# A change to a kernel

A Trainium2 kernel in raw Bass. Each change is traced through the code before it is run; then its result is given, and at the end why.

## The inputs

The reference program's inputs, by name, type and shape:

~~~text
x: float32 [16, 512, 128]
adj: int32 [16, 512, 512]
L0_gnn_W_msg: float32 [128, 128]
L0_gnn_W_upd: float32 [128, 128]
L0_gnn_bias: float32 [128]
L0_ffn_Wq_pk: float32 [128, 1024]
L0_ffn_pk_keys: float32 [2, 128, 8, 64]
L0_ffn_Wq: float32 [128, 1024]
L0_ffn_keys_table: float32 [131072, 128]
L0_ffn_values_table: float32 [131072, 128]
L0_ffn_Wo: float32 [1024, 128]
~~~

## The kernel

This version passes the check below. Parts that the changes do not touch are left out, as marked.

~~~python
from concourse import bass, mybir
from concourse.alu_op_type import AluOpType as ALU
F32 = mybir.dt.float32
BF16 = mybir.dt.bfloat16
U32 = mybir.dt.uint32
I32 = mybir.dt.int32
ACT = mybir.ActivationFunctionType
AX = mybir.AxisListType
P = 128
B, N, D = 16, 512, 128
T = N // P
H = 8
SIDES, NKEYS, DKEY = 2, 128, 64
TOPK = 16
ROWS = NKEYS * NKEYS
GH = H - 1
DENSE = H - 1
SLOTS = GH * T
TOKENS = P // TOPK
# ... lines 20 to 23 left out
HALF_PASSES = NKEYS // 2
PASSES = 2 * HALF_PASSES
# ... lines 26 to 41 stand in the diff
GROUPS = []
for _i in range(TOPK):
# ... lines 44 to 49 left out
LOWEST = -3.4e38
EPS = 1e-5
SCALE = float(D) ** -0.5
def buf(h):
    return 2 if h == GH - 1 else h % 2
def got_no(n):
# ... lines 56 to 65 stand in the diff
    def pb(name):
        return nc.alloc_psum_tensor(name, [P, 512], F32)
    sem = nc.alloc_semaphore
# ... lines 69 to 75 left out
    wo_sb = sb("wo_sb", [P, H, D])
    ident = sb("ident", [P, P])
    ident_b = sb("ident_b", [P, P], BF16)
    mask = sb("mask", [P, N])
    group_of = sb("group_of", [P, GATHERS])
    token_of = sb("token_of", [P, TOKENS])
    band_mask = sb("band_mask", [P, PER_BAND, BAND])
    iota_i = sb("iota_i", [P, NKEYS], I32)
# ... lines 84 to 90 stand in the diff
    sd = sb("sd", [P, T])
    rstd = sb("rstd", [P, T])
# ... lines 93 to 98 left out
    x2 = sb("x2", [P, T, D])
# ... lines 100 to 109 left out
    place = sb("place", [P, T, TOPK], U32)
# ... lines 111 to 118 left out
    qT = [sb(f"qT{i}", [P, N]) for i in range(3)]
    got = [sb(f"got{i}", [P, GATHERS, 2 * D]) for i in range(3)]
    kv = sb("kv", [P, T, 2 * D])
    keyT = sb("keyT", [P, N])
# ... lines 123 to 127 left out
    probT = sb("probT", [P, N])
    headT = sb("headT", [P, P])
    acc = sb("acc", [P, T, D])
    fin = sb("fin", [P, T, D])
# ... lines 132 to 134 left out
    top_f_d = sb("top_f_d", [P, 2, SIDES, TOPK])
# ... lines 136 to 139 left out
    best_d = sb("best_d", [P, 2, TOPK])
    gap_d = sb("gap_d", [P, 2, TOPK])
# ... lines 142 to 148 stand in the diff
    expo = [sb(f"expo{i}", [P, 4, NKEYS]) for i in range(2)]
    wide = [sb(f"wide{i}", [P, 4, NKEYS]) for i in range(2)]
    wideT = [sb(f"wideT{i}", [P, 4 * P]) for i in range(2)]
# ... lines 152 to 157 stand in the diff
    probT_ps = pb("probT_ps")
    const_ps = pb("const_ps")
    dense_ps = pb("dense_ps")
    wideT_ps = pb("wideT_ps")
# ... lines 162 to 167 stand in the diff
    iota_ps = const_ps[:, 16:16 + NCAND]
    cand_row = const_ps[:, 128:128 + 2 * NCAND].rearrange("p (t c) -> p t c", t=2)
    count_ps = const_ps[:, 256:512].rearrange("p (t k) -> p t k", t=2)
    fold_ps = [score_ps, probT_ps]
    gnn_loaded, keys_loaded, heads_loaded = sem("gnn_loaded"), sem("keys_loaded"), sem("heads_loaded")
    x_loaded, adj_loaded, out_stored = sem("x_loaded"), sem("adj_loaded"), sem("out_stored")
    tab_loaded = [sem(f"tab_loaded{i}") for i in range(2)]
    zeroed, consts = sem("zeroed"), sem("consts")
    fold_ready, fold_copied, ones_ready = sem("fold_ready"), sem("fold_copied"), sem("ones_ready")
    x_used, adj_cast = sem("x_used"), sem("adj_cast")
    var_ready, sd_ready = sem("var_ready"), sem("sd_ready")
    xn_ready, xnT_ready, xnT_copied = sem("xn_ready"), sem("xnT_ready"), sem("xnT_copied")
    hu_ready, hu_copied, msg_ready = sem("hu_ready"), sem("hu_copied"), sem("msg_ready")
    q_ready, q_copied = sem("q_ready"), sem("q_copied")
    sim_ready, sim_copied, sim_used = sem("sim_ready"), sem("sim_copied"), sem("sim_used")
    gap_ready, wexp_ready, rows_ready = sem("gap_ready"), sem("wexp_ready"), sem("rows_ready")
    lifted_ready, moved_ready, spread_ready = sem("lifted_ready"), sem("moved_ready"), sem("spread_ready")
    gathered = [sem(f"gathered{t}") for t in range(T)]
    gathered_end = [sem(f"gathered_end{i}") for i in range(PER_BAND)]
    combined, kv_copied = sem("combined"), sem("kv_copied")
    keyT_ready, keyT_copied = sem("keyT_ready"), sem("keyT_copied")
    scored, neg_ready, prob_ready = sem("scored"), sem("neg_ready"), sem("prob_ready")
    probT_ready, probT_copied = sem("probT_ready"), sem("probT_copied")
    headT_ready, headT_copied = sem("headT_ready"), sem("headT_copied")
    projected, added = sem("projected"), sem("added")
    fin_ready, fin_free = sem("fin_ready"), sem("fin_free")
    sim_d_ready, sim_d_copied = sem("sim_d_ready"), sem("sim_d_copied")
    q_d_ready, q_d_copied = sem("q_d_ready"), sem("q_d_copied")
    gap_d_ready, wexp_d_ready, z_ready, shift_ready = (
        sem("gap_d_ready"), sem("wexp_d_ready"), sem("z_ready"), sem("shift_ready"))
    hits_ready, sum_ready, sum_taken = sem("hits_ready"), sem("sum_ready"), sem("sum_taken")
# ... lines 199 to 204 stand in the diff
        return max(n, 0) if isinstance(n, int) else n
    def schedule(eng, first, batch):
        first()
        batch(0, first=True)
# ... lines 209 to 214 left out
    def _(sp):
        def load_x(b):
            sp.dma_start(x_in[:, :, :], x[b].rearrange("(t p) d -> p t d", p=P)).then_inc(x_loaded, 16)
        def load_adj(b):
            sp.dma_start(adj_i[:, :, :], adj[b].rearrange("(t p) j -> p t j", p=P)).then_inc(adj_loaded, 16)
        def store(b):
            sp.wait_ge(fin_ready, (b + 1) * T)
            sp.dma_start(out[b].rearrange("(t p) d -> p t d", p=P), fin[:, :, :]).then_inc(out_stored, 16)
            sp.wait_ge(out_stored, (b + 1) * 16)
            sp.sem_inc(fin_free, 1)
        def load_chunk(b, c, first=False):
            if not (first and c < 2):
                sp.wait_ge(dense_done, b * PASSES + (c - 1) * CHUNK)
            k = (c % (CHUNKS // 2)) * KEYS
            sp.dma_start(tab[c % 2][:, :, :], dense[:, k:k + KEYS, :]).then_inc(tab_loaded[c % 2], 16)
        def first():
            load_x(0)
            sp.dma_start(w_hu[:, 0:D], w_msg).then_inc(gnn_loaded, 16)
            sp.dma_start(w_hu[:, D:2 * D], w_upd).then_inc(gnn_loaded, 16)
            sp.dma_start(bias_all[:, :], bias.partition_broadcast(P)).then_inc(gnn_loaded, 16)
            load_adj(0)
            sp.dma_start(wqpk_sb, wqpk_t).then_inc(keys_loaded, 16)
            sp.dma_start(keys_sb, keys_t).then_inc(keys_loaded, 16)
            sp.dma_start(wq_sb[:, :], wq).then_inc(heads_loaded, 16)
            sp.dma_start(wo_sb[:, :, :], wo.rearrange("(h d) n -> d h n", d=D)).then_inc(heads_loaded, 16)
            sp.sem_inc(fin_free, 1)
            sp.wait_ge(fold_copied, SIDES * H // 4)
        def batch(b, first=False, last=False):
# ... lines 243 to 249 stand in the diff
                    store(b - 1)
                load_chunk(b, c, first)
            if last:
                store(b)
        schedule(sp, first, batch)
    @block.gpsimd
    def _(pool):
        pool.memset(ident[:, :], 0.0).then_inc(zeroed, 1)
        pool.memset(mask[:, :], 0.0).then_inc(zeroed, 1)
        pool.iota(iota_i[:, :], pattern=[[1, NKEYS]], base=0, channel_multiplier=0).then_inc(consts, 1)
# ... lines 260 to 262 left out
        pool.affine_select(out=mask[:, :], in_=mask[:, :], compare_op=ALU.is_ge, fill=LOWEST, base=N - P,
                           pattern=[[-1, N]], channel_multiplier=1).then_inc(consts, 1)
        def first():
            pass
        def batch(b, first=False, last=False):
            for n in range(SLOTS):
                h, t = n // T, n % T
                slot = b * SLOTS + n
                pool.wait_ge(rows_ready, slot + 1)
                pool.sem_inc(held, 1)
                if not (first and n < 3):
                    pool.wait_ge(combined, slot - (got_back(n) - 1))
                    pool.sem_inc(held, 1)
                for c in range(PER_BAND):
                    for g in range(c, GATHERS, PER_BAND):
# ... lines 278 to 281 left out
                        ).then_inc(gathered_end[c] if last and n == SLOTS - 1 else gathered[t], 16)
        schedule(pool, first, batch)
    @block.tensor
    def _(pe):
# ... lines 286 to 301 left out
        def gnn_hu(b):
            pe.wait_ge(xnT_copied, b * 2 + 1)
            for i in range(2):
                for t in (2 * i, 2 * i + 1):
                    last = pe.matmul(front_ps[1 - i][:, (t % 2) * 2 * D:(t % 2 + 1) * 2 * D],
                                     xnT[:, t * P:(t + 1) * P], w_hu[:, :], start=True, stop=True)
                last.then_inc(hu_ready, 1)
        def gnn_msg(b):
            pe.wait_ge(adj_cast, b + 1)
            pe.wait_ge(hu_copied, b * 2 + 2)
            for i in range(2):
                for t in (2 * i, 2 * i + 1):
                    for j in range(T):
                        last = pe.matmul(front_ps[1 - i][:, (t % 2) * 2 * D:(t % 2) * 2 * D + D + 1],
# ... lines 316 to 322 stand in the diff
                pe.wait_ge(sim_d_copied, b * 2 + 1)
            elif h == 4 and not last:
                pe.wait_ge(xnT_copied, b * 2 + 3)
            elif h == 5 and not last:
# ... lines 327 to 333 stand in the diff
                    pe.wait_ge(sim_copied, f * 2)
                for t in (2 * i, 2 * i + 1):
                    last = pe.matmul(front_ps[i][:, (t % 2) * 256:(t % 2 + 1) * 256], x2nT[:, t * P:(t + 1) * P],
                                     w_sim[:, h * 256:(h + 1) * 256], start=True, stop=True)
                last.then_inc(sim_ready, 1)
            pe.wait_ge(sim_copied, f * 2 + 1)
            pe.matmul(front_ps[0][:, :], wq_sb[:, h * D:(h + 1) * D], x2nT[:, :], start=True,
                      stop=True).then_inc(q_ready, 1)
        def front_dense(b, half, f):
            pe.wait_ge(sim_copied, f * 2 + 2)
            pe.wait_ge(xnT_copied, b * 2 + 2)
            for t in (2 * half, 2 * half + 1):
                last = pe.matmul(front_ps[1][:, (t % 2) * 256:(t % 2 + 1) * 256], x2nT[:, t * P:(t + 1) * P],
# ... lines 347 to 361 stand in the diff
            pe.wait_ge(lifted_ready, m + (t0 + nt))
            for q in range(2):
                for u in range(nt):
                    mm = pe.matmul(moved_ps[:, 2 * q + u, :], lifted[:, u, q, :, :].rearrange("p e r -> p (e r)"),
                                   group_of[:, :], start=True, stop=True)
            mm.then_inc(moved_ready, nt)
        def turn(b, k):
# ... lines 369 to 371 left out
            for q in range(4):
                mm = pe.transpose(wideT_ps[:, q * P:(q + 1) * P], wide[k % 2][:, q, :], ident[:, :])
            mm.then_inc(wideT_ready, 1)
        def multiply(b, k):
# ... lines 376 to 380 left out
            if r == 0:
                pe.wait_ge(kv_d_copied, b * 4 + 2 * half)
            pe.wait_ge(wideT_copied, m + 1)
            for u in range(2):
                for v in range(2):
                    mm = pe.matmul(dense_ps[:, v * 2 * D:(v + 1) * 2 * D],
# ... lines 387 to 390 left out
            mm.then_inc(dense_done, 1)
        def passes(b, k0, count, first):
            for k in range(k0, k0 + count):
                if k >= 2:
                    multiply(b, k - 2)
                elif not first:
# ... lines 397 to 424 stand in the diff
            pe.wait_ge(gnn_loaded, 3 * 16)
            transpose_xn(0)
            gnn_hu(0)
# ... lines 428 to 437 left out
            pe.wait_ge(sim_copied, 1)
            pe.matmul(front_ps[0][:, :], wq_sb[:, 0:D], x2nT[:, :], start=True, stop=True).then_inc(q_ready, 1)
# ... lines 440 to 445 left out
            for g in range(4):
                add_hits(0, 0, g)
        def batch(b, first=False, last=False):
            plan = ENDING if last else MIDDLE
            k = 0
            for n in range(SLOTS):
                h, t = n // T, n % T
                slot, s = b * SLOTS + n, b * GH + h
# ... lines 454 to 460 stand in the diff
                        front_dense(b, 1, b * GH + 1)
                    if h == GH - 2 and not last:
# ... lines 463 to 469 stand in the diff
                    multiply(b, PASSES - 1)
                end = last and n == SLOTS - 1
                if not end:
# ... lines 473 to 479 stand in the diff
                        pe.wait_ge(gathered_end[c], BANDS * 16)
                    for j in range(BANDS):
                        g = j * PER_BAND + c
# ... lines 483 to 499 stand in the diff
                if t == 2 and not (last and h == GH - 1):
                    pe.wait_ge(spread_ready, (s + 1) * T + 2)
                    pe.wait_ge(rows_ready, (s + 1) * T + 2)
# ... lines 503 to 533 stand in the diff
    @block.scalar
    def _(act):
        def copy(dst, src, scale=1.0):
            return act.activation(dst, src, ACT.Copy, scale=scale)
        def fold():
            for g in range(SIDES * H // 4):
                act.wait_ge(fold_ready, g + 1)
                copy(w_sim[:, g * 512:(g + 1) * 512], fold_ps[g % 2][:, :]).then_inc(fold_copied, 1)
# ... lines 542 to 544 left out
        def gnn_xnT(b):
            act.wait_ge(xnT_ready, b * 2 + 1)
# ... lines 547 to 553 stand in the diff
                ps = front_ps[1 - i][:, :].rearrange("p (t c) -> p t c", t=2)
                copy(hu[:, 2 * i:2 * i + 2, 0:D], ps[:, :, 0:D])
                copy(hu[:, 2 * i:2 * i + 2, D + 1:], ps[:, :, D:2 * D]).then_inc(hu_copied, 1)
        def gnn_out(b):
            act.wait_ge(xnT_ready, b * 2 + 2)
            copy(x2nT[:, :], front_ps[0][:, :]).then_inc(xnT_copied, 1)
        def front(b, h):
            f = b * GH + h
            for i in range(2):
                act.wait_ge(sim_ready, f * 2 + i + 1)
                act.wait_ge(sim_used, past(f * T + (2 * i - 2)))
                copy(sim[:, 2 * i:2 * i + 2, :], front_ps[i][:, :]).then_inc(sim_copied, 1)
            act.wait_ge(q_ready, f + 1)
            copy(qT[buf(h)][:, :], front_ps[0][:, :], scale=SCALE).then_inc(q_copied, 1)
        def front_dense(b, half):
            act.wait_ge(sim_d_ready, b * 2 + (half + 1))
            copy(sim_d[:, 2 * half:2 * half + 2, :], front_ps[1][:, :]).then_inc(sim_d_copied, 1)
        def query_dense(b):
            act.wait_ge(q_d_ready, b + 1)
            copy(qT_d[:, :], front_ps[0][:, :], scale=SCALE).then_inc(q_d_copied, 1)
        def weights(m, t, nt):
            act.wait_ge(gap_ready, m + (t + nt))
            act.activation(wexp[:, t:t + nt, :], gap[:, t:t + nt, :], ACT.Exp).then_inc(wexp_ready, nt)
        def weights_dense(b, half):
            act.wait_ge(gap_d_ready, b * 2 + (half + 1))
            act.activation(wexp_d[:, :, :], gap_d[:, :, :], ACT.Exp).then_inc(wexp_d_ready, 1)
        def raise_(b, k):
# ... lines 581 to 584 left out
            act.wait_ge(wide_ready, past(m - 1))
            for u in range(2):
                for v in range(2):
                    key = (2 * k + u) % NKEYS
                    last = act.activation(expo[k % 2][:, 2 * u + v, :], sim_d[:, 2 * half + v, 0:NKEYS], ACT.Exp,
                                          bias=shift1[:, 2 * half + v, key:key + 1])
            last.then_inc(expo_ready, 1)
        def take_wideT(b, k):
            m = b * PASSES + k
            act.wait_ge(wideT_ready, m + 1)
            act.wait_ge(dense_done, past(m - 1))
            copy(wideT[k % 2][:, :], wideT_ps[:, :]).then_inc(wideT_copied, 1)
        def take_dense(b, half):
            act.wait_ge(dense_done, b * PASSES + (half + 1) * HALF_PASSES)
            act.wait_ge(z_ready, b * 2 + (half + 1))
            for v in range(2):
                t = 2 * half + v
                copy(kv_d[:, t, :], dense_ps[:, v * 2 * D:(v + 1) * 2 * D],
                     scale=z_inv[:, t:t + 1]).then_inc(kv_d_copied, 1)
        def passes(b, k0, count, first, last):
            for k in range(k0, k0 + count):
# ... lines 606 to 611 left out
                elif not first:
                    take_wideT(b - 1, PASSES - 1)
                if k + 2 < PASSES:
                    raise_(b, k + 2)
# ... lines 616 to 624 stand in the diff
                           scale=-1.0, accum_out=prob_sum[:, :]).then_inc(prob_ready, 1)
        def take_probT(a, t):
            act.wait_ge(probT_ready, a + 1)
            copy(probT[:, 0:(t + 1) * P], probT_ps[:, 0:(t + 1) * P]).then_inc(probT_copied, 1)
# ... lines 629 to 634 stand in the diff
            gnn_adj(0)
            gnn_hu(0)
# ... lines 637 to 640 left out
            front(0, 0)
# ... lines 642 to 647 left out
        def batch(b, first=False, last=False):
            plan = ENDING if last else MIDDLE
            k = 0
            for n in range(SLOTS):
                h, t = n // T, n % T
                slot, s = b * SLOTS + n, b * GH + h
                w = plan[n]
                if t == 0:
                    if h < GH - 1:
                        front(b, h + 1)
                    elif not last:
                        front(b + 1, 0)
                    if h == 0:
                        front_dense(b, 1)
# ... lines 662 to 668 stand in the diff
                    take_dense(b, 1)
                half, of_d, o = None, b, n - PREP[1]
                if o <= 6:
# ... lines 672 to 691 stand in the diff
                if t in (1, 3) and not (last and h == GH - 1):
# ... lines 693 to 714 stand in the diff
        count = [0]
        def link(instruction):
            instruction.then_inc(chain, 1)
            count[0] += 1
            return count[0]
        def after(n):
            dve.wait_ge(chain, n)
# ... lines 722 to 725 left out
        def setup():
# ... lines 727 to 740 left out
            dve.sem_inc(ones_ready, 1)
            restart()
        def norm_stats(src):
# ... lines 744 to 749 left out
            dve.tensor_scalar(var[:, :], meanvar[:, :, 1], EPS, None, ALU.add).then_inc(var_ready, 1)
# ... lines 751 to 869 left out
        def take_moved(m, t0, nt, h):
            dve.wait_ge(moved_ready, m + (t0 + nt))
            dve.sem_inc(held, 1)
            dve.tensor_scalar(rows[:, t0 * GATHERS:(t0 + nt) * GATHERS].rearrange("p (u g) -> p u g", u=nt),
                              moved_ps[:, 0:nt, :], float(h * ROWS), None, ALU.add).then_inc(rows_ready, nt)
            dve.tensor_tensor(
                spread[:, t0:t0 + nt, :, :].rearrange("p t (j c) m -> p (t j) c m", j=BANDS),
                band_mask[:, :, :].unsqueeze(1).broadcast_to([P, nt * BANDS, PER_BAND, BAND]),
                moved_ps[:, 2:2 + nt, :].rearrange("p u (j c) -> p (u j) c", j=BANDS).unsqueeze(3).broadcast_to(
                    [P, nt * BANDS, PER_BAND, BAND]), ALU.mult).then_inc(spread_ready, nt)
# ... lines 880 to 883 left out
        def best_dense(half, part):
# ... lines 885 to 893 left out
            if part == 1:
# ... lines 895 to 900 left out
                dve.sem_inc(shift_ready, 1)
        def count_dense():
            after(link(dve.tensor_scalar(taken_d[:, :, :], left_d[:, :, :], LOWEST, None, ALU.is_equal)))
            for g, n in GROUPS:
                w = RUN[g]
                src = taken_d[:, :, START[g]:START[g] + n * w]
                if w == 1:
                    link(dve.tensor_copy(put[:, :, 0, g:g + n], src))
                else:
                    link(dve.tensor_reduce(put[:, :, 0, g:g + n], src.rearrange("p t (a w) -> p t a w", a=n),
                                           AX.X, ALU.add))
# ... lines 912 to 919 stand in the diff
                last.then_inc(hits_ready, 1)
        def norm_dense(b, half):
            these = slice(2 * half, 2 * half + 2)
            dve.wait_ge(wexp_d_ready, b * 2 + (half + 1))
            dve.sem_inc(held, 1)
            after(link(dve.tensor_reduce(z_inv[:, these], wexp_d[:, :, :], AX.X, ALU.add)))
            after(link(dve.reciprocal(z_inv[:, these], z_inv[:, these])))
            dve.sem_inc(z_ready, 1)
        def take_sum(b, half, g):
            u, side = g // 2, 1 - g % 2
            dve.wait_ge(sum_ready, b * 8 + (half * 4 + g + 1))
            dve.sem_inc(held, 1)
            if side:
                a = link(dve.tensor_scalar(rank1[:, 2 * half + u, :], sum_ps[:, g % 2, :], -1.0, float(TOPK),
                                           ALU.mult, ALU.add))
            else:
                a = link(dve.tensor_copy(count_sb[:, u, :], sum_ps[:, g % 2, :]))
            after(a)
            dve.sem_inc(sum_taken, 1)
        def weigh(b, k):
# ... lines 940 to 944 left out
            dve.wait_ge(wideT_ready, past(m - 1))
# ... lines 946 to 952 left out
        def passes(b, k0, count_, last):
            for k in range(k0, k0 + count_):
                if k + 1 < PASSES:
                    weigh(b, k + 1)
                elif not last:
                    weigh(b + 1, 0)
            return k0 + count_
        def negate(a, t):
            dve.wait_ge(scored, a + 1)
            dve.sem_inc(held, 1)
            n = (t + 1) * P
# ... lines 964 to 969 stand in the diff
            c = link(dve.reciprocal(prob_inv[:, :], prob_sum[:, :]))
            if finish and t == 0:
                dve.wait_ge(fin_free, b + 1)
            dve.wait_ge(projected, a + 1)
            after(c)
            c = link(dve.scalar_tensor_tensor((fin if finish else acc)[:, t, :], proj_ps, prob_inv[:, :],
                                              acc[:, t, :], ALU.mult, ALU.add))
            after(c)
            if finish:
# ... lines 979 to 985 stand in the diff
            norm_scale(x_in, 0)
            gnn_msg(0, first_batch=True)
            norm_scale(x2, 1)
# ... lines 989 to 1004 left out
            norm_dense(0, 0)
            for g in range(4):
                for part in range(4):
                    hit(0, 0, g, part)
                take_sum(0, 0, g)
            weigh(0, 0)
            restart()
        def batch(b, first=False, last=False):
            plan = ENDING if last else MIDDLE
# ... lines 1014 to 1033 stand in the diff
                    rank(s + 1, t0, nt, 0)
                    rank(s + 1, t0, nt, 1)
                if more and t % 2 == 1:
                    pairs_of(t0, nt)
                if half is not None and o == 1:
                    rank_dense(of_d, half, 3)
# ... lines 1040 to 1047 left out
                if half is not None and o == 1:
                    rank_dense(of_d, half, 4)
                if half is not None and o == 2:
# ... lines 1051 to 1062 stand in the diff
                if more and t % 2 == 1:
                    one_hot(t0, nt)
                if half is not None and o == 0:
                    rank_dense(of_d, half, 0)
                if half is not None and o == 1:
                    pairs_dense(of_d)
# ... lines 1069 to 1082 left out
                if half is not None and o == 0:
                    rank_dense(of_d, half, 1)
                k = passes(b, k, w[4], last)
                if more and t % 2 == 1:
                    sum_rows(nt)
# ... lines 1088 to 1107 stand in the diff
                if t == T - 1:
                    restart()
        schedule(dve, first, batch)
    block_ctx.__exit__(None, None, None)
def kernel(x, adj, L0_gnn_W_msg, L0_gnn_W_upd, L0_gnn_bias, L0_ffn_Wq_pk, L0_ffn_pk_keys, L0_ffn_Wq,
# ... lines 1113 to 1118 left out
    keys = np.asarray(L0_ffn_pk_keys)
# ... lines 1120 to 1136 left out
~~~

## The check

Each version is built for the chip and then run in the instruction-level simulator with its race detector on. The run must end, and the outputs must be finite and agree with the reference within bounds. A version can fail by a data race, a semaphore race, a deadlock, NaN or inf, wrong values, a read of memory that it has not written, or a refusal by the build. The simulator fills memory that was never written with NaN and refuses most reads of bytes that still belong to an earlier tile. The race detector takes semaphore waits and drains, with what follows from them, as order. Queue order serves between TensorE's matmuls and transposes, except in the row-tile case below; on another engine it does not order a compute instruction's write after an earlier compute instruction's read, whatever the distance. It also counts as data races, when nothing orders them, two engines on one PSUM bank and 32-partition quadrant, reads included; two matmuls from different row tiles of one tiling mode into one bank and quadrant; and two Pool instructions in which different Q7 cores both read or both write the same 16 partitions, the cores being counted from each operand's start partition. A wait on an engine's compute instruction covers its earlier compute instructions. Most reads of SBUF or PSUM bytes last written under another tensor's name are refused, padding included.

## Change 1, to the kernel above

~~~diff
--- before.py
+++ after.py
@@ -26,16 +26,33 @@
 CHUNK = 4
 KEYS = 2 * CHUNK
 CHUNKS = PASSES // CHUNK
-ONE = (1, 1, 1, 1, 1)
+THREE = (1, 0, 1, 1, 0)
+FOUR = (1, 0, 1, 1, 1)
+FIVE = (1, 1, 1, 1, 1)
 SIX = (2, 1, 1, 1, 1)
-FEW = (1, 1, 0, 0, 0)
+SEVEN = (2, 1, 1, 2, 1)
 NONE = (0, 0, 0, 0, 0)
-MIDDLE = [ONE] + [FEW] * 2 + [ONE] * 12 + [FEW] * 2 + [ONE] * 11
-ENDING = [SIX] + [FEW] * 2 + [SIX] * 12 + [FEW] * 2 + [SIX] * 2 + [ONE] * 6 + [NONE] * 3
-OWN = {15: 0, 16: 1}
+MIDDLE = [
+    FIVE, FOUR, FOUR, THREE,
+    SIX, FOUR, FIVE, THREE,
+    SIX, FIVE, FIVE, FOUR,
+    SIX, FIVE, FIVE, THREE,
+    SIX, FOUR, FIVE, FOUR,
+    SIX, FOUR, FIVE, THREE,
+    SIX, FIVE, FOUR, THREE]
+ENDING = [
+    FIVE, FOUR, FOUR, THREE,
+    SEVEN, FIVE, SIX, FOUR,
+    SEVEN, FIVE, SIX, FIVE,
+    SEVEN, FIVE, SIX, FIVE,
+    SIX, FIVE, SIX, FIVE,
+    SEVEN, FIVE, SIX, FOUR,
+    NONE, NONE, NONE, NONE]
+OWN = {17: 0, 18: 1}
 LEFT = {1: 2, 2: 3}
-OWN_LAST = {15: 0, 16: 1, 25: 2, 26: 3}
+OWN_LAST = {17: 0, 18: 1, 25: 2, 26: 3}
 PREP = {1: 0, 0: 20}
+HITS = {1: {4: (0, 1), 8: (2, 3)}, 0: {24: (0, 1), 26: (2, 3)}}
 RUN = [TOPK // (i + 1) for i in range(TOPK)]
 START = [sum(RUN[:i]) for i in range(TOPK)]
 NCAND = sum(RUN)
@@ -56,10 +73,14 @@
     return n % 3 if n < SLOTS - 1 else 1
 def got_back(n):
     return next(d for d in range(1, 6) if got_no((n - d) % SLOTS) == got_no(n))
-def attend_no(b, n, left, first, last):
-    dense = set(OWN_LAST if last else OWN) | (set() if first else set(LEFT))
-    place = n + len([m for m in dense if m < n]) + left
-    return place if first else b * (SLOTS + T) + (place - 2)
+def dense_tile(b, n, first, last):
+    if n in (OWN_LAST if last else OWN):
+        return (OWN_LAST if last else OWN)[n], b
+    if n in LEFT and not first:
+        return LEFT[n], b - 1
+    return None, b
+def fronts(b, n, last):
+    return b * GH + (min(n // T + 2, GH) if last else n // T + 2)
 def program(nc, x, adj, w_msg, w_upd, bias, wqpk_t, keys_t, wq, table, dense, wo, out):
     def sb(name, shape, dt=F32):
         return nc.alloc_sbuf_tensor(name, shape, dt)
@@ -84,7 +105,7 @@
     iota_f = sb("iota_f", [P, NKEYS])
     x_in = sb("x_in", [P, T, D])
     adj_i = sb("adj_i", [P, T, N], I32)
-    adj_f = sb("adj_f", [P, T, N])
+    adj_f = adj_i[:, :, :].bitcast(F32)
     stats = sb("stats", [P, T, 6])
     meanvar = sb("meanvar", [P, T, 2])
     var = sb("var", [P, T])
@@ -142,7 +163,7 @@
     wexp_d = sb("wexp_d", [P, 2, TOPK])
     z_inv = sb("z_inv", [P, T])
     put = sb("put", [P, 2, SIDES, TOPK])
-    hits = sb("hits", [P, TOPK, NKEYS], BF16)
+    hits = [sb(f"hits{i}", [P, TOPK, NKEYS], BF16) for i in range(2)]
     count_sb = sb("count_sb", [P, 2, NKEYS])
     rank1 = sb("rank1", [P, T, NKEYS])
     shift1 = sb("shift1", [P, T, NKEYS])
@@ -152,6 +173,13 @@
     kv_d = sb("kv_d", [P, T, 2 * D])
     keyT_d = sb("keyT_d", [P, N])
     qT_d = sb("qT_d", [P, N])
+    neg_d = sb("neg_d", [P, N])
+    neg_max_d = sb("neg_max_d", [P, 1])
+    prob_d = sb("prob_d", [P, N])
+    prob_sum_d = sb("prob_sum_d", [P, 1])
+    prob_inv_d = sb("prob_inv_d", [P, 1])
+    probT_d = sb("probT_d", [P, N])
+    headT_d = sb("headT_d", [P, P])
     front_ps = [pb("front_ps0"), pb("front_ps1")]
     comb_ps = pb("comb_ps")
     score_ps = pb("score_ps")
@@ -162,6 +190,11 @@
     keyT_ps = probT_ps[:, 0:P]
     proj_ps = probT_ps[:, 0:D]
     headT_ps = score_ps[:, 0:P]
+    score_d_ps = front_ps[0]
+    headT_d_ps = front_ps[0][:, 0:P]
+    probT_d_ps = front_ps[1]
+    keyT_d_ps = front_ps[1][:, 0:P]
+    proj_d_ps = front_ps[1][:, 0:D]
     moved_ps = score_ps[:, 256:256 + 4 * GATHERS].rearrange("p (q g) -> p q g", q=4)
     sum_ps = comb_ps[:, 256:512].rearrange("p (i k) -> p i k", i=2)
     in_token_ps = const_ps[:, 0:TOKENS]
@@ -199,6 +232,11 @@
     expo_ready, wide_ready = sem("expo_ready"), sem("wide_ready")
     wideT_ready, wideT_copied = sem("wideT_ready"), sem("wideT_copied")
     dense_done, kv_d_copied = sem("dense_done"), sem("kv_d_copied")
+    keyT_d_ready, keyT_d_copied = sem("keyT_d_ready"), sem("keyT_d_copied")
+    scored_d, neg_d_ready, prob_d_ready = sem("scored_d"), sem("neg_d_ready"), sem("prob_d_ready")
+    probT_d_ready, probT_d_copied = sem("probT_d_ready"), sem("probT_d_copied")
+    headT_d_ready, headT_d_copied = sem("headT_d_ready"), sem("headT_d_copied")
+    projected_d, added_d = sem("projected_d"), sem("added_d")
     chain = sem("chain")
     held = sem("held")
     def past(n):
@@ -243,7 +281,7 @@
             if not last:
                 sp.wait_ge(x_used, b + 1)
                 load_x(b + 1)
-                sp.wait_ge(adj_cast, b + 1)
+                sp.wait_ge(msg_ready, b * 2 + 2)
                 load_adj(b + 1)
             for c in range(CHUNKS):
                 if c == 5 and not first:
@@ -316,7 +354,7 @@
                                          adj_f[:, j, t * P:(t + 1) * P], hu[:, j, 0:D + 1],
                                          start=(j == 0), stop=(j == T - 1))
                 last.then_inc(msg_ready, 1)
-        def front(b, h, last=False):
+        def front(b, h, first=False, last=False):
             f = b * GH + h
             if h == 0:
                 pe.wait_ge(xnT_copied, b * 2 + 2)
@@ -327,7 +365,12 @@
                 pe.wait_ge(x_used, b + 2)
             elif h == 2:
                 pe.wait_ge(sim_d_copied, b * 2 + 2)
+                if not first:
+                    pe.wait_ge(added_d, b * 4)
+            elif h == 3:
                 pe.wait_ge(q_d_copied, b + 1)
+            elif h == 6:
+                pe.wait_ge(added_d, b * 4 + 2)
             pe.wait_ge(q_copied, f)
             for i in range(2):
                 if i == 1:
@@ -347,15 +390,15 @@
                                  w_sim[:, DENSE * 256:(DENSE + 1) * 256], start=True, stop=True)
             last.then_inc(sim_d_ready, 1)
         def query_dense(b):
-            pe.wait_ge(q_copied, b * GH + 2)
+            pe.wait_ge(q_copied, b * GH + 3)
             pe.matmul(front_ps[0][:, :], wq_sb[:, DENSE * D:(DENSE + 1) * D], x2nT[:, :], start=True,
                       stop=True).then_inc(q_d_ready, 1)
         def add_hits(b, half, g):
             m = b * 8 + (half * 4 + g)
             pe.wait_ge(hits_ready, m + 1)
-            pe.wait_ge(sum_taken, m)
+            pe.wait_ge(sum_taken, past(m - 1))
             for a in range(TOPK):
-                mm = pe.matmul(sum_ps[:, g % 2, :], ident_b[:, :], hits[:, a, :], start=(a == 0),
+                mm = pe.matmul(sum_ps[:, g % 2, :], ident_b[:, :], hits[g % 2][:, a, :], start=(a == 0),
                                stop=(a == TOPK - 1))
             mm.then_inc(sum_ready, 1)
         def move(m, t0, nt):
@@ -397,28 +440,52 @@
                     multiply(b - 1, PASSES + k - 2)
                 turn(b, k)
             return k0 + count
-        def key_transpose(a, t, src, copied, done):
-            pe.wait_ge(copied, done)
+        def key_transpose(a, t):
+            pe.wait_ge(kv_copied, a + 1)
             pe.wait_ge(added, a)
-            pe.transpose(keyT_ps, src[:, t, 0:D], ident[:, :]).then_inc(keyT_ready, 1)
-        def scores(a, t, queries, keys):
+            pe.transpose(keyT_ps, kv[:, t, 0:D], ident[:, :]).then_inc(keyT_ready, 1)
+        def scores(a, t, queries):
             pe.wait_ge(keyT_copied, a + 1)
-            pe.matmul(score_ps[:, 0:(t + 1) * P], queries[:, t * P:(t + 1) * P], keys[:, 0:(t + 1) * P],
+            pe.matmul(score_ps[:, 0:(t + 1) * P], queries[:, t * P:(t + 1) * P], keyT[:, 0:(t + 1) * P],
                       start=True, stop=True).then_inc(scored, 1)
         def prob_transpose(a, t):
             pe.wait_ge(prob_ready, a + 1)
             for j in range(t + 1):
                 last = pe.transpose(probT_ps[:, j * P:(j + 1) * P], prob[:, j * P:(j + 1) * P], ident[:, :])
             last.then_inc(probT_ready, 1)
-        def values(a, t, src):
+        def values(a, t):
             pe.wait_ge(probT_copied, a + 1)
             for j in range(t + 1):
-                last = pe.matmul(headT_ps, src[:, j, D:2 * D], probT[:, j * P:(j + 1) * P],
+                last = pe.matmul(headT_ps, kv[:, j, D:2 * D], probT[:, j * P:(j + 1) * P],
                                  start=(j == 0), stop=(j == t))
             last.then_inc(headT_ready, 1)
         def project(a, h):
             pe.wait_ge(headT_copied, a + 1)
             pe.matmul(proj_ps, headT[:, :], wo_sb[:, h, :], start=True, stop=True).then_inc(projected, 1)
+        def key_transpose_dense(c, tile, f):
+            pe.wait_ge(kv_d_copied, c - tile + (tile // 2 * 2 + 2))
+            pe.wait_ge(q_copied, f)
+            pe.wait_ge(sim_copied, f * 2)
+            pe.wait_ge(added_d, c)
+            pe.transpose(keyT_d_ps, kv_d[:, tile, 0:D], ident[:, :]).then_inc(keyT_d_ready, 1)
+        def scores_dense(c, tile):
+            pe.wait_ge(keyT_d_copied, c + 1)
+            pe.matmul(score_d_ps[:, 0:(tile + 1) * P], qT_d[:, tile * P:(tile + 1) * P],
+                      keyT_d[:, 0:(tile + 1) * P], start=True, stop=True).then_inc(scored_d, 1)
+        def prob_transpose_dense(c, tile):
+            pe.wait_ge(prob_d_ready, c + 1)
+            for j in range(tile + 1):
+                last = pe.transpose(probT_d_ps[:, j * P:(j + 1) * P], prob_d[:, j * P:(j + 1) * P], ident[:, :])
+            last.then_inc(probT_d_ready, 1)
+        def values_dense(c, tile):
+            pe.wait_ge(probT_d_copied, c + 1)
+            for j in range(tile + 1):
+                last = pe.matmul(headT_d_ps, kv_d[:, j, D:2 * D], probT_d[:, j * P:(j + 1) * P],
+                                 start=(j == 0), stop=(j == tile))
+            last.then_inc(headT_d_ready, 1)
+        def project_dense(c):
+            pe.wait_ge(headT_d_copied, c + 1)
+            pe.matmul(proj_d_ps, headT_d[:, :], wo_sb[:, DENSE, :], start=True, stop=True).then_inc(projected_d, 1)
         def first():
             pe.wait_ge(consts, 3)
             pe.wait_ge(ones_ready, 1)
@@ -454,7 +521,7 @@
                 w = plan[n]
                 if t == 0:
                     if h < GH - 1:
-                        front(b, h + 1, last)
+                        front(b, h + 1, first, last)
                     elif not last:
                         front(b + 1, 0)
                     if h == 0:
@@ -463,7 +530,7 @@
                         pe.wait_ge(q_copied, b * GH + GH)
                         transpose_xn(b * 2 + 3)
                         front_dense(b + 1, 0, b * GH + (GH - 1))
-                if n == 3:
+                if n == 5:
                     query_dense(b)
                 if last and n == SLOTS - 3:
                     multiply(b, PASSES - 2)
@@ -473,7 +540,8 @@
                     pe.wait_ge(gathered[t], s * (GATHERS * 16) + GATHERS * 16)
                 pe.wait_ge(spread_ready, s * T + (T if t >= 2 else 2))
                 pe.wait_ge(kv_copied, slot)
-                sums = 4 + min(4, max(0, n - PREP[1] - 3)) + (0 if last else min(4, max(0, n - PREP[0] - 3)))
+                sums = 4 + len([g for m in HITS[1] if m < n for g in HITS[1][m]]) + (
+                    0 if last else len([g for m in HITS[0] if m < n for g in HITS[0][m]]))
                 pe.wait_ge(sum_taken, b * 8 + sums)
                 for c in range(PER_BAND):
                     if end:
@@ -483,17 +551,22 @@
                         mm = pe.matmul(comb_ps[j * BAND:(j + 1) * BAND, 0:2 * D], spread[:, t, g, :],
                                        got[got_no(n)][:, g, :], start=(c == 0), stop=(c == PER_BAND - 1))
                 mm.then_inc(combined, 1)
-                a = attend_no(b, n, 0, first, last)
+                tile, of = dense_tile(b, n, first, last)
+                c = of * 4 + (tile or 0)
                 k = passes(b, k, w[0], first)
                 if n == 11 and not last:
                     pe.wait_ge(q_copied, b * GH + 4)
                     transpose_xn(b * 2 + 2)
-                if n == 13 and not last:
+                if n == 12 and not last:
                     pe.wait_ge(q_copied, b * GH + 5)
                     gnn_hu(b + 1)
-                if n == 14 and not last:
+                if n == 13 and not last:
                     gnn_msg(b + 1)
-                key_transpose(a, t, kv, kv_copied, slot + 1)
+                key_transpose(slot, t)
+                if tile is not None:
+                    if n in LEFT:
+                        pe.wait_ge(sim_d_copied, b * 2 + 2)
+                    key_transpose_dense(c, tile, fronts(b, n, last))
                 k = passes(b, k, w[1], first)
                 if t == 0:
                     pe.wait_ge(q_copied, s + 1)
@@ -503,31 +576,27 @@
                 if t == 0:
                     pe.wait_ge(spread_ready, s * T + T)
                     pe.wait_ge(rows_ready, s * T + T)
-                scores(a, t, qT[buf(h)], keyT)
+                scores(slot, t, qT[buf(h)])
+                if tile is not None:
+                    if tile == 0:
+                        pe.wait_ge(q_d_copied, b + 1)
+                    scores_dense(c, tile)
                 k = passes(b, k, w[2], first)
                 k = passes(b, k, w[3], first)
-                prob_transpose(a, t)
+                prob_transpose(slot, t)
+                if tile is not None:
+                    prob_transpose_dense(c, tile)
                 k = passes(b, k, w[4], first)
-                if PREP[1] + 3 <= n <= PREP[1] + 6:
-                    add_hits(b, 1, n - PREP[1] - 3)
-                if PREP[0] + 3 <= n <= PREP[0] + 6 and not last:
-                    add_hits(b + 1, 0, n - PREP[0] - 3)
-                values(a, t, kv)
-                project(a, h)
-                tile, of = None, b
-                if n in (OWN_LAST if last else OWN):
-                    tile = (OWN_LAST if last else OWN)[n]
-                elif n in LEFT and not first:
-                    tile, of = LEFT[n], b - 1
+                for g in HITS[1].get(n, ()):
+                    add_hits(b, 1, g)
+                for g in () if last else HITS[0].get(n, ()):
+                    add_hits(b + 1, 0, g)
+                values(slot, t)
                 if tile is not None:
-                    a = attend_no(b, n, 1, first, last)
-                    key_transpose(a, tile, kv_d, kv_d_copied, of * 4 + (tile // 2 * 2 + 2))
-                    if tile == 0:
-                        pe.wait_ge(q_d_copied, b + 1)
-                    scores(a, tile, qT_d, keyT_d)
-                    prob_transpose(a, tile)
-                    values(a, tile, kv_d)
-                    project(a, DENSE)
+                    values_dense(c, tile)
+                project(slot, h)
+                if tile is not None:
+                    project_dense(c)
                 if t in (1, 3) and not (last and h == GH - 1):
                     move((s + 1) * T, *PAIRS[t // 2])
         schedule(pe, first, batch)
@@ -547,7 +616,7 @@
             copy(xnT, front_ps[0][:, :]).then_inc(xnT_copied, 1)
         def gnn_adj(b):
             act.wait_ge(adj_loaded, b * 16 + 16)
-            copy(adj_f[:, :, :], adj_i[:, :, :]).then_inc(adj_cast, 1)
+            copy(adj_f, adj_i[:, :, :]).then_inc(adj_cast, 1)
         def gnn_hu(b):
             for i in range(2):
                 act.wait_ge(hu_ready, b * 2 + i + 1)
@@ -616,9 +685,9 @@
                 elif not last:
                     raise_(b + 1, k + 2 - PASSES)
             return k0 + count
-        def take_keyT(a, t, keys):
+        def take_keyT(a, t):
             act.wait_ge(keyT_ready, a + 1)
-            copy(keys[:, t * P:(t + 1) * P], keyT_ps).then_inc(keyT_copied, 1)
+            copy(keyT[:, t * P:(t + 1) * P], keyT_ps).then_inc(keyT_copied, 1)
         def exponent(a, t):
             act.wait_ge(neg_ready, a + 1)
             act.activation(prob[:, 0:(t + 1) * P], neg[:, 0:(t + 1) * P], ACT.Exp, bias=neg_max[:, :],
@@ -629,6 +698,19 @@
         def take_headT(a):
             act.wait_ge(headT_ready, a + 1)
             copy(headT[:, :], headT_ps).then_inc(headT_copied, 1)
+        def take_keyT_dense(c, tile):
+            act.wait_ge(keyT_d_ready, c + 1)
+            copy(keyT_d[:, tile * P:(tile + 1) * P], keyT_d_ps).then_inc(keyT_d_copied, 1)
+        def exponent_dense(c, tile):
+            act.wait_ge(neg_d_ready, c + 1)
+            act.activation(prob_d[:, 0:(tile + 1) * P], neg_d[:, 0:(tile + 1) * P], ACT.Exp, bias=neg_max_d[:, :],
+                           scale=-1.0, accum_out=prob_sum_d[:, :]).then_inc(prob_d_ready, 1)
+        def take_probT_dense(c, tile):
+            act.wait_ge(probT_d_ready, c + 1)
+            copy(probT_d[:, 0:(tile + 1) * P], probT_d_ps[:, 0:(tile + 1) * P]).then_inc(probT_d_copied, 1)
+        def take_headT_dense(c):
+            act.wait_ge(headT_d_ready, c + 1)
+            copy(headT_d[:, :], headT_d_ps).then_inc(headT_d_copied, 1)
         def first():
             root(0)
             gnn_xnT(0)
@@ -662,7 +744,7 @@
                     if h == GH - 2 and not last:
                         gnn_out(b + 1)
                         front_dense(b + 1, 0)
-                if n == 3:
+                if n == 5:
                     query_dense(b)
                 if last and n == SLOTS - 3:
                     take_wideT(b, PASSES - 1)
@@ -672,20 +754,23 @@
                     half = 1
                 elif n >= PREP[0] and not last:
                     half, of_d, o = 0, b + 1, n - PREP[0]
-                a = attend_no(b, n, 0, first, last)
+                tile, of = dense_tile(b, n, first, last)
+                c = of * 4 + (tile or 0)
                 k = passes(b, k, w[0], first, last)
                 act.wait_ge(combined, slot + 1)
                 copy(kv[:, t, :], comb_ps[:, 0:2 * D]).then_inc(kv_copied, 1)
+                if n == 12 and not last:
+                    gnn_hu(b + 1)
                 k = passes(b, k, w[1], first, last)
-                take_keyT(a, t, keyT)
+                take_keyT(slot, t)
+                if tile is not None:
+                    take_keyT_dense(c, tile)
                 if n == 9 and not last:
                     root(b * 2 + 2)
                 if n == 11 and not last:
                     gnn_xnT(b + 1)
                 if n == 12 and not last:
                     gnn_adj(b + 1)
-                if n == 13 and not last:
-                    gnn_hu(b + 1)
                 if n == 17 and not last:
                     root(b * 2 + 3)
                 k = passes(b, k, w[2], first, last)
@@ -693,22 +778,17 @@
                     weights((s + 1) * T, *PAIRS[t // 2])
                 if half is not None and o == 2:
                     weights_dense(of_d, half)
-                exponent(a, t)
+                exponent(slot, t)
+                if tile is not None:
+                    exponent_dense(c, tile)
                 k = passes(b, k, w[3], first, last)
-                take_probT(a, t)
+                take_probT(slot, t)
+                if tile is not None:
+                    take_probT_dense(c, tile)
                 k = passes(b, k, w[4], first, last)
-                take_headT(a)
-                tile = None
-                if n in (OWN_LAST if last else OWN):
-                    tile = (OWN_LAST if last else OWN)[n]
-                elif n in LEFT and not first:
-                    tile = LEFT[n]
+                take_headT(slot)
                 if tile is not None:
-                    a = attend_no(b, n, 1, first, last)
-                    take_keyT(a, tile, keyT_d)
-                    exponent(a, tile)
-                    take_probT(a, tile)
-                    take_headT(a)
+                    take_headT_dense(c)
         schedule(act, first, batch)
     @block.vector
     def _(dve):
@@ -912,8 +992,10 @@
             after(count[0])
         def hit(b, half, g, part):
             u, side = g // 2, 1 - g % 2
+            if part == 0:
+                dve.wait_ge(sum_ready, past(b * 8 + half * 4 + g - 1))
             for a in range(part * 4, part * 4 + 4):
-                last = dve.tensor_scalar(hits[:, a, :], iota_f[:, :], top_f_d[:, u, side, a:a + 1],
+                last = dve.tensor_scalar(hits[g % 2][:, a, :], iota_f[:, :], top_f_d[:, u, side, a:a + 1],
                                          put[:, u, side, a:a + 1], ALU.is_equal, ALU.mult)
                 last = link(last) if a < TOPK - 1 else last
             if part == 3:
@@ -964,6 +1046,13 @@
             dve.tensor_tensor_reduce(out=neg[:, 0:n], in0=score_ps[:, 0:n], in1=mask[:, N - n:N], scale=-1.0,
                                      scalar=-LOWEST, op0=ALU.add, op1=ALU.min,
                                      accum_out=neg_max[:, :]).then_inc(neg_ready, 1)
+        def negate_dense(c, tile):
+            dve.wait_ge(scored_d, c + 1)
+            dve.sem_inc(held, 1)
+            n = (tile + 1) * P
+            dve.tensor_tensor_reduce(out=neg_d[:, 0:n], in0=score_d_ps[:, 0:n], in1=mask[:, N - n:N], scale=-1.0,
+                                     scalar=-LOWEST, op0=ALU.add, op1=ALU.min,
+                                     accum_out=neg_max_d[:, :]).then_inc(neg_d_ready, 1)
         def add(a, t, b, finish, renew):
             dve.wait_ge(prob_ready, a + 1)
             dve.sem_inc(held, 1)
@@ -979,7 +1068,21 @@
                 dve.sem_inc(fin_ready, 1)
             dve.sem_inc(added, 1)
             if renew:
-                link(dve.tensor_copy(acc[:, t, :], x2[:, t, :]))
+                after(link(dve.tensor_copy(acc[:, t, :], x2[:, t, :])))
+        def add_dense(c, tile, left):
+            dve.wait_ge(prob_d_ready, c + 1)
+            dve.sem_inc(held, 1)
+            i = link(dve.reciprocal(prob_inv_d[:, :], prob_sum_d[:, :]))
+            dve.wait_ge(projected_d, c + 1)
+            after(i)
+            i = link(dve.scalar_tensor_tensor((fin if left else acc)[:, tile, :], proj_d_ps, prob_inv_d[:, :],
+                                              acc[:, tile, :], ALU.mult, ALU.add))
+            after(i)
+            if left:
+                dve.sem_inc(fin_ready, 1)
+            dve.sem_inc(added_d, 1)
+            if left:
+                after(link(dve.tensor_copy(acc[:, tile, :], x2[:, tile, :])))
         def first():
             setup()
             gnn_in(0)
@@ -1014,20 +1117,22 @@
             k = 0
             for n in range(SLOTS):
                 h, t = n // T, n % T
-                s = b * GH + h
+                slot, s = b * SLOTS + n, b * GH + h
                 w = plan[n]
                 more = not (last and h == GH - 1)
                 m = (s + 1) * T
                 t0, nt = PAIRS[t // 2]
                 half, of_d, o = None, b, n - PREP[1]
-                if o <= 6:
+                if n <= max(HITS[1]):
                     half = 1
                 elif n >= PREP[0] and not last:
                     half, of_d, o = 0, b + 1, n - PREP[0]
+                sets = HITS[1].get(n, ()) if half == 1 else HITS[0].get(n, ()) if half == 0 else ()
                 def hit_part(part):
-                    if half is not None and 3 <= o <= 6:
-                        hit(of_d, half, o - 3, part)
-                a = attend_no(b, n, 0, first, last)
+                    for g in sets:
+                        hit(of_d, half, g, part)
+                tile, of = dense_tile(b, n, first, last)
+                c = of * 4 + (tile or 0)
                 k = passes(b, k, w[0], last)
                 hit_part(0)
                 if more and t % 2 == 0:
@@ -1051,12 +1156,14 @@
                     best_dense(half, 1)
                 if n == 8 and not last:
                     gnn_in(b + 1)
-                if n == 15 and not last:
+                if n == 14 and not last:
                     gnn_msg(b + 1)
                 if n == 16 and not last:
                     norm_stats(x2)
                 k = passes(b, k, w[2], last)
-                negate(a, t)
+                negate(slot, t)
+                if tile is not None:
+                    negate_dense(c, tile)
                 hit_part(2)
                 if more and t % 2 == 0:
                     rank(s + 1, t0, nt, 3)
@@ -1088,20 +1195,12 @@
                     lift(m, t0, nt)
                 if half is not None and o == 0:
                     rank_dense(of_d, half, 2)
-                if half is not None and 3 <= o <= 6:
-                    take_sum(of_d, half, o - 3)
+                for g in sets:
+                    take_sum(of_d, half, g)
                 final = h == GH - 1 and (last or t < 2)
-                add(a, t, b, final, final and not last)
-                tile, of = None, b
-                if n in (OWN_LAST if last else OWN):
-                    tile = (OWN_LAST if last else OWN)[n]
-                elif n in LEFT and not first:
-                    tile, of = LEFT[n], b - 1
+                add(slot, t, b, final, final and not last)
                 if tile is not None:
-                    a = attend_no(b, n, 1, first, last)
-                    negate(a, tile)
-                    left = n in LEFT
-                    add(a, tile, of, left, left)
+                    add_dense(c, tile, n in LEFT)
                 if t in (1, 3) and more:
                     dve.wait_ge(combined, s * T + (t + 1))
                     take_moved(m, t0, nt, h + 1 if h < GH - 1 else 0)
~~~

### Trace

1. The hunks, in order.
- Plan tables: `MIDDLE`, `ENDING`, `OWN`, `LEFT` and `HITS` now set passes, dense tiles and hit groups per slot.
- `attend_no` is replaced by `dense_tile` and `fronts`.
- `adj_f` becomes a bitcast of `adj_i`, and `load_adj` now waits on `msg_ready`.
- `hits` becomes two buffers, indexed `g % 2`.
- New SBUF for dense attention: `neg_d`, `prob_d`, `probT_d`, `headT_d` and small columns.
- New PSUM views on `front_ps[0]` and `front_ps[1]`, and new `*_d` semaphores.
- `front` gains waits at h = 2, 3 and 6. `query_dense` moves to n = 5, `gnn_hu` to 12, PE `gnn_msg` to 13 and DVE `gnn_msg` to 14.
- `add_hits` waits `past(m - 1)` instead of `m`, and `hit` gains a `sum_ready` wait.
- Dense attention is interleaved on PE, ACT and DVE. `add` and `add_dense` end their renewing copy with `after`.

2. Do the plans still give 128 passes? MIDDLE rows sum to 16, 18, 20, 19, 19, 18, 18, which is 128. ENDING rows sum to 16, 22, 23, 23, 22, 22, 0, also 128, and they finish before `multiply(b, PASSES - 2)` at n = 25. All engines read the same tuples, so the counts agree.

3. Is the adjacency bitcast safe? `copy(adj_f, adj_i[:, :, :])` reads and writes the same 4-byte elements, under one tensor. PE `gnn_msg(b)` waits `adj_cast` b+1. The reload of batch b+1 waits `msg_ready` b*2+2, which is both increments of `gnn_msg(b)`, so the last matmul reading the bytes is over. ACT casts again only after `adj_loaded`. The float view is written before it is read.

4. Space: `adj_f` gave back 4*512*4 = 8192 bytes per partition. `hits` adds 4096, the three N-wide buffers 6144, `headT_d` 512 and the columns 12. Growth is 2572 bytes. The total cannot be formed, because many allocations are not printed. PSUM gets only views, with no new bank.

5. Does dense attention collide with `front` in `front_ps`?
- n = 17, b = 0: `fronts` gives 6, so PE waits `q_copied` 6 and `sim_copied` 12. Those are ACT's copies of `front(0, 5)`, issued at n = 16.
- n = 20: `front(0, 6)` waits `added_d` 2, met by tiles 0 and 1 at slots 17 and 18.
- n = 1, b = 1: tile 2 of batch 0 waits `kv_d_copied` 4, `q_copied` 9 and `sim_d_copied` 4, so `front_dense(1, 1)` has left `front_ps[1]`. At n = 4, `front(1, 2)` waits `added_d` 4.
- Last batch, n = 25: `fronts` caps at b*7+7, which `front(b, 6)` reaches, and `take_dense(b, 1)` comes earlier on ACT.
Inside one tile each hand-over has its own semaphore: keyT copied, scored, negated, exponent, probT copied, headT copied, projected, added. The bank is released each time before the next writer.

6. The moved GNN work: at n = 12 PE `gnn_hu(b + 1)` waits `q_copied` b*7+5, given by ACT's `front(b, 4)` at the top of that slot. ACT takes hu after its kv copy, and PE issued `combined` before `gnn_hu`. There is no cycle. At n = 13 `gnn_msg` waits `hu_copied` and `adj_cast`, both produced in slot 12. `front(b, 5)` at n = 16 waits `x_used` b+2; that increment is in unprinted DVE lines.

7. `query_dense` at n = 5 waits `q_copied` b*7+3, the query of `front(b, 2)` copied at n = 4. `front(b, 3)` at n = 8 waits `q_d_copied` b+1. ACT rewrites `qT_d` only after `q_d_ready`, and that PE instruction follows the LEFT scores of slots 1 and 2.

8. The two `hits` buffers: before part 0 of group g, DVE waits `sum_ready` b*8+half*4+g-1, so groups up to g-2 have been summed. For g = 2 at n = 8 that is base+1, so group 0 has finished with `hits[0]`. The buffer reuse is covered.

9. Does the loosened `add_hits` wait protect PSUM? `sum_ps = comb_ps[:, 256:512]` viewed as i = 2 halves of 128 columns. Both halves lie in one 2 KiB bank, on all four quadrants. Run b = 0, n = 4, `HITS[1][4] = (0, 1)`, half = 1, base 4.
- DVE `hit_part` fills groups 0 and 1 before either sum is taken, so `hits_ready` reaches 6.
- PE `add_hits(0, 1, 0)`: m = 4, `wait_ge(hits_ready, 5)`, `wait_ge(sum_taken, 3)`. It writes `sum_ps[:, 0, :]` and raises `sum_ready` to 5.
- PE `add_hits(0, 1, 1)`: m = 5, `wait_ge(hits_ready, 6)`, `wait_ge(sum_taken, 4)`. The prologue's four sums already gave 4, so it starts at once and writes `sum_ps[:, 1, :]`.
- DVE `take_sum(0, 1, 0)`: `wait_ge(sum_ready, 5)`, then it reads `sum_ps[:, 0, :]`.

10. Does anything else order that read against group 1's matmuls? DVE waits for 5, while group 1 raises 6, so the read does not wait for it. PE would need `sum_taken` 5, which comes only after the read, but asks for 4. The hits of group 1 precede `take_sum` of group 0 in DVE's stream, so `hits_ready` gives no order either. The old `wait_ge(sum_taken, m)` asked for 5. The Trainium skill's page "PSUM — Partial Sum Buffer" says a TensorE write and a VectorE access to one bank and quadrant collide even at disjoint columns. The halved columns therefore do not help.

11. Is the prologue affected too? `first()` on DVE does four parts of `hit` and then `take_sum` for each g, with `after(a)` before `sum_taken`. `hits_ready` g+2 therefore follows the read of group g, and PE is held. The fault begins at slot 4 of batch 0 and recurs at n = 8 and, outside the last batch, at 24 and 26.

12. Remaining places: `spread`/`got` combining waits `sum_taken` 4+len(earlier groups), 4 at n = 4 and 6 at n = 5, so later slots are clear of the bank. `fin` and `acc` tiles in `add_dense` follow `projected_d` and the chain.

13. Forecast: no build refusal or deadlock appears in the printed lines. The unordered pair is group 1's matmuls against DVE's read of group 0 in the `comb_ps` bank. It holds on every schedule and should be reported as a PSUM bank data race in the first batch.

Verdict before the run: it fails with a data race (chance of passing: 4 in 100).

### Result

The version failed with a data race.

~~~text
PsumBankConflict: PSUM bank conflict (core 0): DVE READ(comb_ps) and the earlier PE WRITE(comb_ps) both use PSUM bank 2, partitions 0-31, and nothing orders them: the earlier instruction is PE instruction #458 and engine DVE is only synchronized with PE instructions through #442.
Prior Instruction I-5443 :  PE Matmult out=[dt.float32@comb_ps_set+384:[[512, 128], [1, 128]]] in=[dt.bfloat16@hits1_set+1920:[[2048, 128], [1, 128]], dt.bfloat16@ident_b_set:[[128, 128], [1, 128]]] start_tensor_calc=False stop_tensor_calc=True tile_size=(128, 128) tile_position=(0, 0)  update:S[sum_ready]++1
Current Instruction I-19787 : DVE TensorScalarPtr out=[dt.float32@rank1_set+256:[[512, 128], [1, 128]]] in=[dt.float32@comb_ps_set+256:[[512, 128], [1, 128]], -1, 16] op0=AluOpType.mult reverse0=False op1=AluOpType.add reverse1=False apply_transpose=False is_tensor_scalar_addr=False is_scalar_tensor_tensor=False is_tensor_tensor_scan=False negate_second_output=False  update:S[chain]++1
~~~

## Trying a fix

Steps 9 and 10 found it. PE #458 is group 1's last matmul (`hits1_set+1920`, output column 384); DVE's I-19787 reads group 0 at column 256 into `rank1_set+256`, synchronized only through #442, 16 matmuls earlier. `add_hits` must again await every earlier `take_sum`.

~~~diff
--- before.py
+++ after.py
@@ -397,5 +397,5 @@
             m = b * 8 + (half * 4 + g)
             pe.wait_ge(hits_ready, m + 1)
-            pe.wait_ge(sum_taken, past(m - 1))
+            pe.wait_ge(sum_taken, m)
             for a in range(TOPK):
                 mm = pe.matmul(sum_ps[:, g % 2, :], ident_b[:, :], hits[g % 2][:, a, :], start=(a == 0),
~~~

Group 1 at slot 4 now awaits `sum_taken` 5, which follows DVE's read of group 0; slots 8, 24 and 26 are held likewise. No cycle appears: `take_sum` of group 0 needs `sum_ready` 5, raised before that wait, and both groups' hits are already written. Space is unchanged. The remaining risk is a second fault in the interleaved dense attention or in left-out lines, which this early conflict could have hidden. Chance of passing: 82 in 100.

The patched version passed the check.

The pass confirms the order in the simulator; the patched version was not run on a chip. The patch cures the fault by restoring the earlier wait. It gives up only PE's run into group 1 before group 0's read; the two `hits` buffers and paired groups stay. "`add_hits` must again await" is too strong: a read that waited for `sum_ready` 6 would also order the pair. The run showed no second fault.

## Why change 1 failed

The rule is in the message and on the Trainium skill's PSUM page: a TensorE write and a VectorE read in one bank and quadrant collide when they overlap in time, even at disjoint columns, so order must cover the bank and quadrant and not the half.

Before the change, `wait_ge(sum_taken, m)` gave that order: each group's matmuls followed the read of the group before, with one group to a slot.

On a chip an overlap gives `PSUM_COLLISION` and mostly wrong read data; not run there.

The trace in hindsight. The forecast of a PSUM bank data race in the first batch was right, and steps 9 and 10 decided it. Recounting gives 128 passes in each plan, 2572 bytes of growth, and `sum_taken` 4 and 6 at n = 4 and 5. Step 11 correctly clears the prologue through `hits_ready`. Step 6 left the `x_used` increment to lines not printed. The failing result leaves the closures of steps 3 and 5 to 8 unconfirmed by itself; the patched version keeps those lines and passes, which supports them in the simulator.

To carry over. When a change lets TensorE run one group ahead in a buffer split by columns inside one PSUM bank, check that every access by another engine to that bank in the same 32-partition quadrants, reads of the earlier half included, is ordered against the later group's matmuls too, since disjoint columns do not separate the engines.
